# A change to a kernel

A Trainium2 kernel in raw Bass. Each change is traced through the code before it is run; then its result is given, and at the end why.

## The inputs

From the reference program:

~~~python
kernel_name = 'mk_xattn_seq_d4_seqx_r4_e2b37e'
~~~

The reference program's inputs, by name, type and shape:

~~~text
x: float32 [2, 1024, 256]
ctx_1024: float32 [2, 77, 256]
itok_BxS_0_255: int32 [2, 1024]
mask_Bx1x1xS2_if1: int32 [2, 1, 1, 77]
L0_xattn_w_qkv: float32 [256, 768]
L0_xattn_b_qkv: float32 [768]
L0_xattn_w_ckv: float32 [256, 512]
L0_xattn_b_ckv: float32 [512]
L0_xattn_g1: float32 [256]
L0_xattn_be1: float32 [256]
L0_xattn_g2: float32 [256]
L0_xattn_be2: float32 [256]
L0_xattn_gf: float32 [256]
L0_xattn_bf: float32 [256]
L0_xattn_w1: float32 [256, 1024]
L0_xattn_b1: float32 [1024]
L0_xattn_w2: float32 [1024, 256]
L0_xattn_b2: float32 [256]
L1_xattn_Wq: float32 [3, 256, 256]
L1_xattn_bq: float32 [3, 256]
L1_xattn_Wk: float32 [3, 256, 256]
L1_xattn_bk: float32 [3, 256]
L1_xattn_Wv: float32 [3, 256, 256]
L1_xattn_bv: float32 [3, 256]
L1_xattn_gamma: float32 [3, 256]
L1_xattn_beta: float32 [3, 256]
L1_xattn_Wff: float32 [3, 256, 256]
L1_xattn_bff: float32 [3, 256]
L2_xattn_gamma_q: float32 [256]
L2_xattn_gamma_kv: float32 [256]
L2_xattn_Wq: float32 [256, 256]
L2_xattn_Wk: float32 [256, 256]
L2_xattn_Wv: float32 [256, 256]
L2_xattn_Wo: float32 [256, 256]
L3_xattn_wv: float32 [16, 16]
L3_xattn_wk: float32 [16, 16]
L3_xattn_wq: float32 [16, 16]
L3_xattn_w_out: float32 [256, 256]
L3_xattn_b_out: float32 [256]
L3_xattn_g1: float32 [256]
L3_xattn_beta1: float32 [256]
L3_xattn_w_ff1: float32 [256, 1024]
L3_xattn_b_ff1: float32 [1024]
L3_xattn_w_ff2: float32 [1024, 256]
L3_xattn_b_ff2: float32 [256]
L3_xattn_g2: float32 [256]
L3_xattn_beta2: float32 [256]
~~~

## The kernel

This version passes the check below. Parts that the changes do not touch are left out, as marked.

~~~python
from contextlib import ExitStack
import concourse.bass as bass
from concourse import mybir
F32 = mybir.dt.float32
F32R = mybir.dt.float32r
BF16 = mybir.dt.bfloat16
I32 = mybir.dt.int32
ALU = mybir.AluOpType
ACT = mybir.ActivationFunctionType
AX = mybir.AxisListType
ds = bass.ds
B, T, D, F, SC = 2, 1024, 256, 1024, 77
P = 128
TOK = B * T
NT = TOK // P
TB = T // P
CH = 512
NC = TOK // CH
KT = D // P
# ... lines 20 to 22 left out
COLS = {"L0q": 0, "L0k": 2, "L0c": 4, "L0f": 6, "L1q": 14, "L1k": 20, "L3f": 26, "g1": 34, "be1": 36,
# ... lines 24 to 27 left out
NEG3_ROUND = -9.972771014849226e+19
# ... lines 29 to 34 left out
class LoadSems:
    def __init__(self, s):
        (self.x, self.w0, self.w1a, self.w1b, self.w1c, self.w2, self.w3, self.ctx, self.masks, self.cleared,
         self.out) = s[0:11]
        self.x_chunks = s[11:15]
class NormSems:
    def __init__(self, s):
        self.step, self.var_ready, self.std_ready, self.scale_ready, self.normed, self.weighted, self.finished = s
class TurnSems:
    def __init__(self, s):
        self.turned, self.taken = s
class SquareSems:
    def __init__(self, s):
        self.product2, self.taken2 = s
class FeedForwardSems:
    def __init__(self, s):
        self.hid_product, self.hid_ready, self.hid_high, self.hid_split, self.hid_used, self.added, \
            self.x_high, self.x_split = s
class SplitSems:
    def __init__(self, s):
        self.w_high, self.w_low = s
class ProjectSems:
    def __init__(self, s):
        self.product, self.evacuated, self.split, self.step, self.v_product, self.v_taken, self.v_ready = s[0:7]
        self.stored, self.v_stored, self.first_part = s[7:11], s[11:15], s[15]
class AttentionSems:
    def __init__(self, s):
        (self.s_ready, self.p_ready, self.gated, self.pv_tile, self.copied, self.chunk_ready, self.chunk_free,
         self.max_ready, self.max_split, self.cleared, self.summed, self.denominated, self.tile_summed,
         self.denominators_copied, self.first_rows) = s[0:15]
        self.loaded = s[15:22]
        self.rows_sent = s[22:25]
class WindowSems:
    def __init__(self, s):
        (self.ctx_moments, self.ctx_rooted, self.ctx_scaled, self.ctx_turned, self.ctx_taken, self.kv_product,
# ... lines 70 to 75 stand in the diff
class ContextSems:
    def __init__(self, s):
        self.key_product, self.keys_ready, self.value_product, self.values_ready, self.zeros_found = s
class LayerSems:
    def __init__(self, s):
        (self.turned, self.taken, self.f_product, self.f_taken, self.split, self.v_product, self.v_taken,
         self.v_ready, self.encoded, self.keyed, self.diagonal, self.scored, self.centred, self.raised, self.summed,
         self.weighed, self.p_turned, self.p_taken, self.valued, self.added) = s[0:20]
        self.stored, self.v_stored = s[20:24], s[24:28]
class FeatureItem:
    def __init__(self, mms, n, func, bias, reverse, dst):
        self.mms, self.n, self.func, self.bias, self.reverse, self.dst = mms, n, func, bias, reverse, dst
class ValueItem:
    def __init__(self, mms, p, row, g, dst):
        self.mms, self.p, self.row, self.g, self.dst = mms, p, row, g, dst
class KeyTile:
    def __init__(self, c, kind, j, diag, q0, first, last, index):
        self.c, self.kind, self.j, self.diag, self.q0 = c, kind, j, diag, q0
        self.first, self.last, self.index = first, last, index
class Attention:
    def __init__(self, dh, n, ctx, self_keys, causal, window, scale, masked, query_mask):
        self.dh, self.n, self.ctx, self.self, self.causal = dh, n, ctx, self_keys, causal
        self.window, self.scale, self.masked, self.query_mask = window, scale, masked, query_mask
class LayerItems:
    def __init__(self, features, values):
        self.features, self.values = features, values
class Weights:
    def __init__(self, qkv=None, ckv=None, w1=None, w2=None, out=None, bd=None):
        self.qkv, self.ckv, self.w1, self.w2, self.out, self.bd = qkv, ckv, w1, w2, out, bd
# ... lines 105 to 107 left out
def program(nc, ctx, a, out):
    def sb(name, shape, dt=F32):
        return ctx.enter_context(nc.sbuf_tensor(name, shape, dt))
    def lasting(prefix, n):
        return [ctx.enter_context(nc.semaphore(f"{prefix}_{i}")) for i in range(n)]
    sets = [[ctx.enter_context(nc.semaphore(f"set{r}_{i}")) for i in range(SEMAPHORES)] for r in range(3)]
    taken = {}
    def sems(stage, kind, count):
        n = taken.get(stage, 0)
        taken[stage] = n + count
        assert taken[stage] <= SEMAPHORES
        return kind(sets[stage % 3][n:n + count])
    def dram(name, shape, dt):
        return nc.dram_tensor(name, shape, dt, kind="Internal").ap()
    X = sb("x_res", [P, NT, D])
    Y = sb("y_tok", [P, NT * D])
    XT = sb("x_feat", [P, NT * D])
    WA = sb("w_even", [P, 6656])
    WB = sb("w_odd", [P, 4096])
    RA = sb("rows_even", [P, len(ROWS_L3) + 1, D])
    RB = sb("rows_odd", [P, len(ROWS_L1), D])
    STK = sb("stacks", [P, 2, 8192], F32R)
    VS = sb("v_group", [P, 2, 1152])
# ... lines 131 to 133 left out
    MB = sb("mask_rows", [P, TOK], BF16)
    COL = sb("cols", [P, NCOLS])
    CTXN = sb("ctx_tok", [P, B, D])
    CTXT = sb("ctx_feat", [P, KT, B * SC])
    ID = sb("ident", [P, P])
# ... lines 139 to 150 left out
    RS = sb("rstd", [P, NT])
# ... lines 152 to 155 left out
    MP = sb("neg_max_parts", [32, 3, 3, P], BF16)
# ... lines 157 to 160 left out
    KB = sb("key_bias", [P, NT])
    QM = sb("query_mask", [P, NT])
    KSUM = sb("key_sum", [P, NT])
    MI = sb("mask_int", [P, B * SC + B], I32)
# ... lines 165 to 167 left out
    PS = ctx.enter_context(nc.psum_tensor("banks", [P, 8, CH], F32))
    X2 = X[:, :, :].rearrange("p t d -> p (t d)")
    Y3 = Y[:, :].rearrange("p (t d) -> p t d", d=D)
    XTF = XT[:, :].rearrange("p (k n) -> p k n", k=KT)
# ... lines 172 to 178 left out
    V16 = dram("v16", (B, 4, P, 9, 128), F32)
# ... lines 180 to 182 left out
    def next_stage(e, who):
# ... lines 184 to 186 left out
        if who == "gpsimd":
            for sem in sets[(stages[who] - 1) % 3][0:taken.get(stages[who] - 1, 0)]:
                e.sem_clear(sem)
    def need(e, sem, value):
        if not (isinstance(value, int) and value <= 0):
            e.wait_ge(sem, value)
# ... lines 193 to 198 left out
    W3 = Weights(w1=wview(WA, 0, KT, F), w2=wview(WA, 2048, F // P, D), out=wview(WA, 4096, KT, D),
                         bd=[WA[:, 4608 + 128 * j:4608 + 128 * (j + 1)] for j in range(5)])
# ... lines 201 to 216 left out
    def load_more(e):
        for w, name in ((W0.w1, "w1"), (W0.w2, "w2")):
            e.dma_start(w, kp(a[name])).then_inc(ld.w1c, 16)
        e.dma_start(RB[:, :, :], a["rows1"].partition_broadcast(P)).then_inc(ld.w1a, 16)
# ... lines 221 to 227 left out
    def load_block3(e):
# ... lines 229 to 231 left out
        e.wait_ge(ld.cleared, 1)
        for j, n in enumerate("qkv"):
            for h in range(8):
                e.dma_start(W3.bd[j][16 * h:16 * h + 16, 16 * h:16 * h + 16], a["w3" + n]).then_inc(ld.w3, 16)
        e.dma_start(MI[:, 0:B * SC], a["mask"].rearrange("b s -> (b s)").partition_broadcast(P)).then_inc(ld.w3, 16)
        e.dma_start(MI[0:SC, B * SC:B * SC + B], a["mask"].rearrange("b s -> s b"), allow_slow_non_contiguous=True).then_inc(ld.w3, 16)
# ... lines 238 to 263 left out
    def ln(stage):
        return sems(stage, NormSems, 7)
# ... lines 266 to 269 left out
    def ln_steps(e, s, src, mode, eps, add=None, weighted=None, arrived=None):
        def statistics(c):
# ... lines 272 to 288 left out
            elif mode == "unbiased":
                e.tensor_scalar(VE[:, v], var, D / (D - 1.0), None, ALU.mult).then_inc(s.var_ready, 1)
            else:
                e.tensor_scalar(VE[:, v], var, eps, None, ALU.add).then_inc(s.var_ready, 1)
        def scales(c):
# ... lines 294 to 303 left out
            e.scalar_tensor_tensor(NB[:, v], MV[:, v, 0], -1.0, RS[:, v], ALU.mult, ALU.mult).then_inc(s.scale_ready, 1)
# ... lines 305 to 308 left out
    def ln_vector(e, s, src, mode, eps, add=None, weighted=None, arrived=None):
# ... lines 310 to 334 left out
    def ln_scalar(e, s, src, dst, mode, tn=None, cols=None):
# ... lines 336 to 342 left out
    def turn_chunk(e, s, c, src, ready=None):
# ... lines 344 to 351 left out
    def take_turned(e, s, c, cols=None):
        for k in range(KT):
            n = 2 * c + k
            scale, bias = cols or (None, None)
            e.wait_ge(s.turned, n + 1)
            e.activation(XTF[:, k, c * CH:(c + 1) * CH], PS[:, 4 + n % 4, :], ACT.Identity,
                         scale=1.0 if scale is None else COL[:, scale + k:scale + k + 1],
                         bias=0.0 if bias is None else COL[:, bias + k:bias + k + 1]).then_inc(s.taken, 1)
    def turn_tensor(e, s, src, ready=None):
        for c in range(NC):
            turn_chunk(e, s, c, src, ready)
    def turn_scalar(e, s, cols=None):
        for c in range(NC):
            take_turned(e, s, c, cols)
    def turn_square_tensor(e, tn, sq, w, src, ready=None):
# ... lines 367 to 372 left out
    def tokens(src3):
        return lambda t, k: src3[:, t, k * P:(k + 1) * P]
    def turn_ctx_tensor(e, s, src, ready=None, value=1):
# ... lines 376 to 403 left out
    def project_tensor(e, s, sections):
        for is_feature, it, i in in_order(sections):
            if is_feature:
                need(e, s.split, i - 3)
                for j, (l, r) in enumerate(it.mms):
                    m = e.matmul(PS[0:P, i % 4, 0:it.n], l, r, start=(j == 0), stop=(j == len(it.mms) - 1))
                m.then_inc(s.product, 1)
            else:
                need(e, s.v_taken, i - 3)
                for sl, mms in it.mms:
                    for j, (l, r) in enumerate(mms):
                        m = e.matmul(PS[0:it.p, 4 + i % 4, sl], l, r, start=(j == 0), stop=(j == len(mms) - 1))
                m.then_inc(s.v_product, 1)
    def project_scalar(e, s, sections, parts):
        for is_feature, it, i in in_order(sections):
            if not is_feature:
                continue
            e.wait_ge(s.product, i + 1)
            need(e, s.split, i - 1)
            e.activation(RBUF[:, i % 2, 0:it.n], PS[:, i % 4, 0:it.n], it.func, bias=it.bias).then_inc(s.evacuated, 1)
            if i >= 4:
                e.wait_ge(s.stored[i % 4], 16 * (i // 4))
            e.activation(part(parts, it, i, 0), PS[:, i % 4, 0:it.n], it.func, bias=it.bias).then_inc(s.first_part, 1)
    def project_vector(e, s, sections, parts, relu):
# ... lines 428 to 453 left out
        for is_feature, it, i in in_order(sections):
# ... lines 455 to 460 left out
            if parts == 3:
                p2, p3 = (part(parts, it, i, k) for k in (1, 2))
# ... lines 463 to 467 left out
    def project_sync(e, s, sections, parts, relu, A):
# ... lines 469 to 487 left out
        for number, (is_feature, it, i) in enumerate(in_order(sections)):
# ... lines 489 to 505 left out
    def project(stage):
        return sems(stage, ProjectSems, 16)
    def q_items(b, w, off, dst, bias, func, diag=False):
        its = []
        for half in range(T // CH):
            c = b * (T // CH) + half
            for m in range(KT):
                if diag:
                    mms = [(w, XTF[:, m, c * CH:(c + 1) * CH])]
                else:
                    mms = [(w[:, k, off + m * P:off + (m + 1) * P], XTF[:, k, c * CH:(c + 1) * CH]) for k in range(KT)]
                its.append(FeatureItem(
                    mms=mms, n=CH, func=func, bias=0.0 if bias is None else COL[:, bias + m:bias + m + 1],
                    reverse=dst is k3_dst, dst=dst(b, m)[:, :, half * CH:(half + 1) * CH]))
        return its
    def c_items(w, off, dst, bias, func, diag=False):
        its = []
        for m in range(KT):
            if diag:
                mms = [(w, CTXT[:, m, :])]
            else:
                mms = [(w[:, k, off + m * P:off + (m + 1) * P], CTXT[:, k, :]) for k in range(KT)]
            its.append(FeatureItem(
                mms=mms, n=B * SC, func=func, bias=0.0 if bias is None else COL[:, bias + m:bias + m + 1],
                reverse=dst is c3_dst, dst=dst(m)))
        return its
    q3_dst = lambda b, m: Q3[b * 2 + m].rearrange("k d h n -> (d h) k n")
    k3_dst = lambda b, m: K3[b * 2 + m].rearrange("k d h n -> (d h) k n")
    c3_dst = lambda m: C3[:, :, :, m].rearrange("k d h b n -> (d h) k (b n)")
# ... lines 535 to 537 left out
    def v_items(b, w, off, rowv, dst, ngroup, tile0):
        its = []
        for t in range(b * TB, (b + 1) * TB):
            mms = [(XTF[:, k, t * P:(t + 1) * P], w[:, k, off:off + D]) for k in range(KT)]
# ... lines 542 to 544 left out
    def vc_items(w, off, rowv, dst, ngroup, diag=False):
        its = []
        for b in range(B):
            lhs = [CTXT[:, k, b * SC:(b + 1) * SC] for k in range(KT)]
            if diag:
                mms = [(slice(k * P, (k + 1) * P), [(lhs[k], w)]) for k in range(KT)]
            else:
                mms = [(slice(0, D), [(lhs[k], w[:, k, off:off + D]) for k in range(KT)])]
            its.append(ValueItem(mms=mms, p=SC, row=rowv, g=ngroup,
                                       dst=dst[b, :, 0:SC, 0, :].rearrange("g p w -> p g w")))
        return its
    def attention(stage, dh, groups, ctx_keys=False, self_keys=False, causal=False, window=False, scale=1.0,
                  masked=False, query_mask=False, constants_kept=False, norm=None):
        A = Attention(dh=dh, n=groups, ctx=ctx_keys, self_keys=self_keys, causal=causal, window=window, scale=scale,
                            masked=masked, query_mask=query_mask)
        A.sums = dh == 64 and self_keys
        A.s = sems(stage, AttentionSems, 25)
        A.nh = 4 if dh == 16 else 2
        A.slots = (3 if self_keys else 7) if dh == 16 else (2 if self_keys else 3)
        A.turn = 3
        A.loop = False
        A.ahead = 1 if self_keys else 2
        A.pairs = A.nh // 2
        A.tiles = []
        for c in range(2):
# ... lines 570 to 572 left out
            for i, (kind, j) in enumerate(keys):
                diag = causal and kind == "self" and j >= 4 * c
                A.tiles.append(KeyTile(c=c, kind=kind, j=j, diag=diag, q0=P * (j - 4 * c) if diag else 0,
                                               first=i == 0, last=i == len(keys) - 1, index=len(A.tiles)))
        A.nt = len(A.tiles)
        A.nt0 = sum(t.c == 0 for t in A.tiles)
        A.steps = A.nt * A.pairs
        A.chunks = []
# ... lines 581 to 588 left out
        A.halved = self_keys and dh == 64
        A.norm = norm
        A.halves = [[i for i, (kind, h, of, _) in enumerate(A.chunks)
                     if (kind == "ctx" or of[0][0] < TB // 2) == (c == 0)] for c in range(2)]
        A.outs = ("E",) if dh == 16 else ("D", "E")
        A.parts = 3 if dh == 16 else 2
        A.work = [order(A, r) for r in range(-1, A.n + 1)]
        q_loads, kv_loads = (3, 4 * (ctx_keys + self_keys)) if dh == 16 else (3, 4)
        A.loads = q_loads + kv_loads * self_keys
        if dh == 64 and self_keys:
            A.loads = 4
        A.first_loads = (4 if dh == 16 else 7) * (not self_keys) + 4 * (dh == 64 and self_keys)
        A.constants_kept = constants_kept
        A.first_in_front = dh == 64
# ... lines 603 to 646 left out
        turn = sum(count(k + 1) for k in range(A.turn)) if A.loop else 0
# ... lines 648 to 672 left out
    STK1 = STK[:, :, :].rearrange("p u n -> p (u n)")
    VS1 = VS[:, :, :].rearrange("p u n -> p (u n)")
# ... lines 675 to 698 left out
    def load_group(e, A, g, u, pieces=(0, 1, 2, 3), cols=slice(0, T)):
# ... lines 700 to 733 left out
    def load_context(e, A, piece):
        sem = A.s.loaded[0]
        if piece == 3:
            V = V16 if A.dh == 16 else V64
            e.dma_start(VS1[0:SC, 0:A.n * P].rearrange("p (g w) -> p g w", g=A.n),
                        V.rearrange("b g p t w -> p (b g) t w")[0:SC, :, 0, :]).then_inc(sem, 16)
        elif A.dh == 16:
            k = slot16(A, 0)[1]
            row = sum(16 * (k1 - k0) for k0, k1 in K_RUNS[:piece])
            k0, k1 = K_RUNS[piece]
            e.dma_start(k[row:row + 16 * (k1 - k0), :, 0:SC],
                        C3[k0:k1].rearrange("k d h m b n -> (k d) (h m b) n")).then_inc(sem, 16)
        else:
            ka, kb = (x.bitcast(F32) for x in slot64(A, 0)[2:])
            dst, part = [(ka[0:64], 0), (ka[64:P], 0), (kb[0:64], 1)][piece]
            for b in range(B):
                e.dma_start(dst[:, 4 * b:4 * b + 4, 0:SC],
                            C2[part, :, b].rearrange("(h d) n -> d h n", d=64)).then_inc(sem, 16)
    LOAD_PIECES = 4
    def load_first(e, A, piece):
        load_group(e, A, 0, 0, (piece,))
# ... lines 755 to 809 left out
    def clear_slots(e, A):
        s = A.s
        if A.ctx:
            for u in range(A.slots if A.self else 1):
                fill(e, V_SLOTS[u][:, 0:P] if A.self else VS1[:, 0:A.n * P], 0.0)
        for u in range(0 if A.constants_kept else A.slots):
            if A.dh == 16:
                if A.self or u == 0:
                    k = slot16(A, u)[1]
                    fill(e, k[:, :, 0:P], 0.0)
                    fill(e, k[K16:K16 + M_ROWS, :, 0:SC], 1.0)
                if A.self:
                    fill(e, k[K16:K16 + M_ROWS, :, P:P + T], 1.0)
            else:
                qa, qb, ka, kb = (x.bitcast(F32) for x in slot64(A, u))
                fill(e, qb[64:96, :, :], 0.0)
                if A.self or u == 0:
                    if A.ctx:
                        fill(e, ka[:, :, :], 0.0)
                        fill(e, kb[0:64, :, :], 0.0)
                    fill(e, kb[64:96, :, :], 0.0)
                    fill(e, kb[64:66, :, 0:T if A.self else SC], 1.0)
        e.drain().then_inc(s.cleared, 1)
# ... lines 833 to 1234 left out
        scale, bias = cols or (None, None)
# ... lines 1236 to 1567 left out
    def context_tensor(e, s):
# ... lines 1569 to 1575 left out
        for b in range(B):
            for j in range(3):
                cols = slice(64 * j, 64 * j + P)
                o = PS[0:KROWS, 4 + b, j * P:(j + 1) * P]
                for k in range(KT):
                    e.matmul(o, REP[:, k, b, KROWS * j:KROWS * (j + 1)], W1[0]["v"][:, k, cols], start=k == 0, stop=False,
                             skip_group_check=True)
# ... lines 1583 to 1625 left out
        def add(table, key, use=True):
            if use:
                table[key] = len(table)
# ... lines 1629 to 1651 left out
    def layer_tensor(e, s, nm, l, front, items, A):
        turns, features, values = layer_numbers(front)
        depth = 1 if front else 2
        def turn(kind, c, src):
            for k in range(KT):
                n = turns[kind, c, k]
                need(e, s.taken, n - 1)
                for j in range(4):
                    m = e.transpose(PS[:, 2 + n % 2, j * P:(j + 1) * P], src[:, 4 * c + j, k * P:(k + 1) * P], ID[:, :])
                m.then_inc(s.turned, 1)
        def turn_mask(c):
# ... lines 1663 to 1665 left out
            for j in range(4):
                m = e.matmul(PS[:, 2 + n % 2, j * P:(j + 1) * P], ONEB[:, :], DK[:, j, :], start=True, stop=True,
                             skip_group_check=True)
# ... lines 1669 to 1765 left out
    def layer_scalar(e, s, nm, l, front):
        turns, features, values = layer_numbers(front)
        norm = -1 if front else 1
        def take(kind, c, cols=None):
            for k in range(KT):
                n = turns[kind, c, k]
                e.wait_ge(s.turned, n + 1)
                scale, bias = cols or (None, None)
                e.activation(XTF[:, k, c * CH:(c + 1) * CH], PS[:, 2 + n % 2, :], ACT.Identity,
                             scale=1.0 if scale is None else COL[:, scale + k:scale + k + 1],
                             bias=0.0 if bias is None else COL[:, bias + k:bias + k + 1]).then_inc(s.taken, 1)
        def take_mask(c):
            n = turns["mask", c, 0]
            e.wait_ge(s.turned, n + 1)
            e.activation(MB[:, c * CH:(c + 1) * CH], PS[:, 2 + n % 2, :], ACT.Copy).then_inc(s.taken, 1)
# ... lines 1781 to 1786 left out
        def take_projected(c, j):
# ... lines 1788 to 1793 left out
            if i >= 4:
                e.wait_ge(s.stored[i % 4], 16 * (i // 4))
            e.activation(LPART[i % 4][:, 0, :], PS[:, n % 2, :], ACT.Relu, bias=bias).then_inc(s.f_taken, 1)
        def raise_to(t):
            e.wait_ge(s.centred, t + 1)
            p = PROB[t % 2][:, 0:4 * SC]
            e.activation(p, p, ACT.Exp, scale=0.125).then_inc(s.raised, 1)
# ... lines 1801 to 1838 left out
    def layer_vector(e, s, nm, l, front, items, A):
# ... lines 1840 to 1849 left out
        def centre(t):
# ... lines 1851 to 1855 left out
            e.tensor_tensor(PROB[t % 2][:, 0:4 * SC].rearrange("p (h n) -> p h n", h=4), o,
                            MX[:, 0:4].unsqueeze(2).broadcast_to([P, 4, SC]), ALU.subtract).then_inc(s.centred, 1)
        def total(t):
# ... lines 1859 to 1864 left out
            e.tensor_scalar(weight(t), rec, QM[:, t:t + 1], None, ALU.mult).then_inc(s.summed, 1)
        def add(t):
            e.wait_ge(s.valued, t + 1)
            e.tensor_tensor(X[:, t, :], X[:, t, :], PS[:, 7, 0:D], ALU.add).then_inc(s.added, 1)
        def leaky(c, p):
# ... lines 1870 to 1872 left out
            e.wait_ge(s.v_product, n + 1)
            e.tensor_tensor(y, value_bank(front, n).rearrange("p (t d) -> p t d", t=2),
                            row(RB, ROWS_L1, f"bff{l}").unsqueeze(1).broadcast_to([P, 2, D]), ALU.add).then_inc(s.v_taken, 1)
# ... lines 1876 to 1888 left out
        def split(c, j):
            i = 4 * c + j
            e.wait_ge(s.f_taken, features["f", c, j] + 1)
            e.tensor_tensor(LPART[i % 4][:, 1, :], LBUF[:, i % 2, :], LPART[i % 4][:, 0, :].bitcast(F32), ALU.subtract)\
                .then_inc(s.split, 1)
        def value(c, j):
            n, i = values["v", c, j], 4 * c + j
            e.wait_ge(s.v_product, n + 1)
            if i >= 4:
                e.wait_ge(s.v_stored[i % 4], 16 * (i // 4))
            e.tensor_tensor(LVAL[i % 4], value_bank(front, n)[:, 0:D], items.values[c][j].row, ALU.add).then_inc(s.v_taken, 1)
# ... lines 1900 to 1912 left out
        for t in range(0 if front else 4, LSTEPS):
            c, i = divmod(t, 4)
            ok = lambda d: 0 <= c + d < NC
            if t == FIRST_PASS:
                e.memset(MXP[:, :], LOWEST)
                e.wait_ge(s.taken, turns["mask", 1, 0] + 1)
# ... lines 1919 to 1952 left out
    def layer_gpsimd(e, s, nm, l, front, A):
        turns, features, values = layer_numbers(front)
        norm = -1 if front else 1
        def weigh(t):
# ... lines 1957 to 1959 left out
            e.tensor_tensor(p, p, w, ALU.mult).then_inc(s.weighed, 1)
# ... lines 1961 to 1976 left out
        if not front:
            e.drain().then_inc(A.s.cleared, 1)
        for t in range(0 if front else 4, LSTEPS):
# ... lines 1980 to 1985 left out
            if front and t == 8:
                e.drain().then_inc(A.s.cleared, 1)
# ... lines 1988 to 1992 left out
            for n in weighed_now:
                e.wait_ge(nm.normed, n + 1)
                e.tensor_tensor(four(X, n), four(Y3, n), wide(row(RB, ROWS_L1, f"gamma{l}")), ALU.mult).then_inc(nm.weighted, 1)
    def layer_sync(e, s, items, A):
        for c in range(NC):
            for j in range(4):
                i = 4 * c + j
                if i == 8:
                    for u in range(4):
                        e.wait_ge(s.v_stored[u], 32)
                    e.wait_ge(A.s.cleared, 1)
                    load_group(e, A, 0, 0, (3,))
                e.wait_ge(s.split, i + 1)
                e.dma_start(items.features[c][j].dst, LPART[i % 4].bitcast(F32)).then_inc(s.stored[j], 16)
                e.wait_ge(s.v_ready, i + 1)
                e.dma_start(items.values[c][j].dst, LVAL[i % 4].rearrange("p (g w) -> p g w", g=2)).then_inc(s.v_stored[j], 16)
                if c in (1, 2) and j > 0:
                    if j == 1:
                        e.wait_ge(s.stored[0], 16 * c + 16)
                        e.wait_ge(s.stored[2], 16 * c)
                        e.wait_ge(A.s.cleared, 1)
                    load_group(e, A, 0, 0, (j - 1,), slice((c - 1) * CH, c * CH))
        send_first_rows(e, A, 0)
        for u in range(4):
            e.wait_ge(s.stored[u], 16 * NC)
            e.wait_ge(s.v_stored[u], 16 * NC)
    EPS_RMS, EPS_DEN = 1.1920929e-07, 1e-06
    UNITS = NT // 2
# ... lines 2021 to 2027 stand in the diff
    XU = XT[:, 0:1024].rearrange("p (s k n) -> p s k n", s=2, k=KT)
# ... lines 2029 to 2035 stand in the diff
    SW, WT = (OT[:, 2 * NH3 * i:2 * NH3 * (i + 1)] for i in range(2))
    WN = OT[:, 4 * NH3:8 * NH3].rearrange("p (s n) -> p s n", s=2)
    DEN = OT[:, 8 * NH3:8 * NH3 + 32].rearrange("p (t h) -> p t h", t=2)
# ... lines 2039 to 2042 left out
    def window_prepare_gpsimd(e):
        e.wait_ge(ld.w3, 16 * W3_LOADS)
        e.tensor_tensor(CTXG[0:SC], CTXN[0:SC, :, :], gkv[0:SC, :].unsqueeze(1).broadcast_to([SC, B, D]), ALU.mult)
        for j in range(2):
            e.tensor_copy(W3.bd[3 + j].rearrange("p (d h) -> p d h", h=8), W3.bd[j].rearrange("p (h d) -> p d h", h=8))
    def window_prepare_scalar(e, hot):
        e.wait_ge(ld.w2, 64)
        for k in range(KT):
            e.activation(WQ[:, k, :].rearrange("p (f h d) -> p f h d", f=KT, h=8), by_head(W2["q"][:, k, :]), ACT.Identity,
                         scale=COL[:, COLS["gq"] + k:COLS["gq"] + k + 1])
        e.wait_ge(ld.masks, 16)
        for j in range(NEAR):
            e.activation(HOT[0:SC, j, :], IDX[0:SC, :], ACT.Square, bias=SHIFT[0:SC, j:j + 1]).then_inc(hot.squared, 1)
# ... lines 2056 to 2062 stand in the diff
                for k in range(KT):
                    m = e.transpose(PS[:, 4, k * D + i * P:k * D + (i + 1) * P], X[:, 2 * u + i, k * P:(k + 1) * P], ID[:, :])
            m.then_inc(s.turned, 1)
        def queries(u):
            e.wait_ge(s.taken, u + 1)
            need(e, s.q_taken, u)
            for i in range(2):
                for k in range(KT):
                    m = e.matmul(PS[:, 5, i * D:(i + 1) * D], XU[:, u % 2, k, i * P:(i + 1) * P], WQ[:, k, :],
                                 start=k == 0, stop=k == KT - 1, skip_group_check=True)
            m.then_inc(s.q_product, 1)
        def gather(t, near, cols, done):
            for j in range(NEAR):
                for part in (KV_H, KV_L):
                    m = e.matmul(near[:, j, :], HOT[0:SC, j, t * P:(t + 1) * P], part[0:SC, t // TB, cols],
                                 start=part is KV_H, stop=part is KV_L, skip_group_check=True)
            m.then_inc(done, 1)
        def gather_keys(t):
            need(e, s.k_used, t)
            gather(t, K_NEAR, slice(0, D), s.k_gathered)
        def gather_values(t):
            need(e, s.v_taken, t)
            gather(t, V_NEAR, slice(D, 2 * D), s.v_gathered)
        def turn_back(u):
            e.wait_ge(s.summed, 2 * u + 2)
# ... lines 2088 to 2094 stand in the diff
            need(e, s.added, u)
            for i in range(2):
                for k in range(KT):
# ... lines 2098 to 2103 stand in the diff
        m.then_inc(s.ctx_turned, 1)
        turn(0)
        e.wait_ge(s.ctx_taken, 1)
        for b in range(B):
            for k in range(KT):
                e.matmul(PS[0:SC, b, 0:D], CTXGT[:, k, b * SC:(b + 1) * SC], by_head(W2["k"][:, k, :]),
                         start=k == 0, stop=k == KT - 1, skip_group_check=True)
            for k in range(KT):
                m = e.matmul(PS[0:SC, b, D:2 * D], CTXGT[:, k, b * SC:(b + 1) * SC], W2["v"][:, k, :],
                             start=k == 0, stop=k == KT - 1, skip_group_check=True)
# ... lines 2114 to 2139 stand in the diff
            e.activation(XU[:, u % 2], PS[:, 4, :].rearrange("p (k n) -> p k n", k=KT), ACT.Copy).then_inc(s.taken, 1)
        def root(c):
            e.wait_ge(s.moments, c + 1)
            e.activation(SD[:, 4 * c:4 * c + 4], VE[:, 4 * c:4 * c + 4], ACT.Sqrt, scale=16.0).then_inc(s.rooted, 1)
        def take_queries(u):
            e.wait_ge(s.q_product, u + 1)
            e.wait_ge(s.scaled, u // 2 + 1)
            need(e, s.k_used, 2 * u - 2)
            for i in range(2):
                m = e.activation(QU[:, u % 2, i, :], PS[:, 5, i * D:(i + 1) * D], ACT.Identity,
                                 scale=RS[:, 2 * u + i:2 * u + i + 1])
            m.then_inc(s.q_taken, 1)
        def take_values(t):
            e.wait_ge(s.v_gathered, t + 1)
            need(e, s.summed, t - 3)
            e.activation(VN[:, t // 2 % 2, t % 2], V_NEAR, ACT.Copy).then_inc(s.v_taken, 1)
        def take_back(u):
            e.wait_ge(s.o_turned, u + 1)
            need(e, s.o_product, u - 1)
            e.activation(OU[:, u % 2], PS[:, 6, :].rearrange("p (k n) -> p k n", k=KT), ACT.Copy).then_inc(s.o_taken, 1)
        e.wait_ge(s.ctx_turned, 1)
        e.activation(CTXGT.rearrange("p k (b n) -> p k b n", b=B),
                     PS[:, 6, :].rearrange("p (k b n) -> p k b n", k=KT, b=B)[:, :, :, 0:SC], ACT.Copy).then_inc(s.ctx_taken, 1)
# ... lines 2163 to 2167 left out
        e.wait_ge(s.ctx_scaled, 1)
        for b in range(B):
            e.activation(KV_H[0:SC, b, :], PS[0:SC, b, :], ACT.Identity, scale=RS[0:SC, 8 + b:9 + b])
            m = e.activation(KV_F[0:SC, b, :], PS[0:SC, b, :], ACT.Identity, scale=RS[0:SC, 8 + b:9 + b])
# ... lines 2172 to 2181 stand in the diff
            if u + 2 < UNITS:
# ... lines 2183 to 2191 stand in the diff
            e.drain()
            e.scalar_tensor_tensor(VE[0:p, v], VE[0:p, v], EPS_RMS, var, ALU.add, ALU.add).then_inc(done, 1)
        def moments(c):
            for t in range(4 * c, 4 * c + 4):
# ... lines 2196 to 2201 left out
        def scale(c):
            e.wait_ge(s.rooted, c + 1)
            e.reciprocal(RS[:, 4 * c:4 * c + 4], SD[:, 4 * c:4 * c + 4]).then_inc(s.scaled, 1)
        def score(t):
            u, i = divmod(t, 2)
            e.wait_ge(s.q_taken, u + 1)
            e.wait_ge(s.k_gathered, t + 1)
            e.tensor_tensor(QK[:, i], K_NEAR, QU[:, u % 2, i, :].unsqueeze(1).broadcast_to([P, NEAR, D]), ALU.mult)\
                .then_inc(s.k_used, 1)
            e.drain()
            e.tensor_reduce(SW[:, NH3 * i:NH3 * (i + 1)], QK[:, i].rearrange("p j (h d) -> p (j h) d", d=16), AX.X, ALU.add)
        def weigh(u):
# ... lines 2214 to 2224 left out
            e.tensor_tensor(WN[:, u % 2].rearrange("p (t j h) -> p t j h", t=2, j=NEAR), w,
                            DEN.unsqueeze(2).broadcast_to([P, 2, NEAR, 16]), ALU.mult).then_inc(s.weighed, 1)
        def add(u):
            e.wait_ge(s.o_product, u + 1)
            x = X[:, 2 * u:2 * u + 2, :]
            e.tensor_tensor(x, x, PS[:, 7, :].rearrange("p (t n) -> p t n", t=2), ALU.add).then_inc(s.added, 1)
# ... lines 2231 to 2236 left out
        mean_square(slice(8, 8 + B), SC, s.ctx_moments)
        moments(0)
        e.wait_ge(s.ctx_rooted, 1)
        e.reciprocal(RS[0:SC, 8:8 + B], SD[0:SC, 8:8 + B]).then_inc(s.ctx_scaled, 1)
# ... lines 2241 to 2271 stand in the diff
    ln1 = [ln(5), ln(7), ln(9)]
    at1 = [None] + [attention(4 + 2 * l, 64, 4, self_keys=True, scale=0.125, masked=True, query_mask=True,
# ... lines 2274 to 2291 stand in the diff
    sections0 = [(q_items(b, W0.qkv, 0, q3_dst, COLS["L0q"], ID_F) + q_items(b, W0.qkv, D, k3_dst, COLS["L0k"], ID_F),
                  v_items(b, W0.qkv, 2 * D, bv0, V16, 4, 1)) for b in range(B)]
    sections0[0] = (c_items(W0.ckv, 0, c3_dst, COLS["L0c"], ID_F) + sections0[0][0],
                    vc_items(W0.ckv, D, bcv0, V16, 4) + sections0[0][1])
    items1 = []
    for l in (1, 2):
        w, bv = W1[l], row(RB, ROWS_L1, f"bv{l}")
        q, k, v = [], [], []
        for b in range(B):
            q += q_items(b, w["q"], 0, q2_dst, COLS["L1q"] + 2 * l, RELU)
            k += q_items(b, w["k"], 0, k2_dst, COLS["L1k"] + 2 * l, RELU)
            v += v_items(b, w["v"], 0, bv, V64, 2, 0)
# ... lines 2304 to 2311 stand in the diff
    block = ctx.enter_context(nc.Block())
    @block.sync
    def _(e):
        nxt = lambda: next_stage(e, "sync")
# ... lines 2316 to 2337 left out
        attention_sync(e, at1[2])
        load_block2(e)
        nxt()
        e.dma_start(IDX, a["idx"].rearrange("b t -> (b t)").partition_broadcast(P)).then_inc(ld.masks, 16)
# ... lines 2342 to 2350 stand in the diff
        o = out.rearrange("b (t p) d -> p (b t) d", p=P)
        for c in range(NC):
            e.wait_ge(ln3o.finished, c + 1)
# ... lines 2354 to 2356 left out
    def _(e):
        nxt = lambda: next_stage(e, "gpsimd")
# ... lines 2359 to 2369 left out
        e.memset(WA[:, 4608:4992], 0.0).then_inc(ld.cleared, 1)
# ... lines 2371 to 2373 left out
        nxt()
        attention_gpsimd(e, at1[2])
        nxt()
# ... lines 2377 to 2386 stand in the diff
    @block.tensor
    def _(e):
        nxt = lambda: next_stage(e, "tensor")
        nxt()
        turn_ctx_tensor(e, tn0c, CTXN)
        turn_tensor(e, tn0, tokens(Y3), ln0.normed)
        nxt()
        project_tensor(e, p0, sections0)
# ... lines 2395 to 2397 left out
        first_ffn_tensor(e, ff0, sp0, cx, ln0f, tn0f)
# ... lines 2399 to 2403 left out
        layer_tensor(e, ly[1], ln1[1], 1, False, items1[1], at1[2])
        nxt()
        attention_tensor(e, at1[2])
# ... lines 2407 to 2417 stand in the diff
        last_ffn_tensor(e, ff3, sp3, tn3o, sq3, ln3, tn3f)
    @block.scalar
    def _(e):
        nxt = lambda: next_stage(e, "scalar")
# ... lines 2422 to 2425 left out
        project_scalar(e, p0, sections0, 3)
# ... lines 2427 to 2442 left out
            square_root(e, ln1[2], c)
            normalise(e, ln1[2], c, X, Y3, "unbiased")
        for c in range(2, NC):
# ... lines 2446 to 2456 stand in the diff
        last_ffn_scalar(e, ff3, sp3, tn3o, sq3, ln3, tn3f, ln3o)
    @block.vector
    def _(e):
        nxt = lambda: next_stage(e, "vector")
# ... lines 2461 to 2463 left out
        project_vector(e, p0, sections0, 3, False)
# ... lines 2465 to 2467 left out
        first_ffn_vector(e, ff0, cx, ln02, ln0f)
# ... lines 2469 to 2473 left out
        layer_vector(e, ly[1], ln1[1], 1, False, items1[1], at1[2])
        nxt()
        attention_vector(e, at1[2])
# ... lines 2477 to 2488 stand in the diff
        last_ffn_vector(e, ff3, sq3, ln3, ln3o)
def kernel(**inputs):
    import numpy as np
# ... lines 2492 to 2526 left out
~~~

## The check

Each version is built for the chip and then run in the instruction-level simulator with its race detector on. The run must end, and the outputs must be finite and agree with the reference within bounds. A version can fail by a data race, a semaphore race, a deadlock, NaN or inf, wrong values, a read of memory that it has not written, or a refusal by the build. The simulator fills memory that was never written with NaN and refuses most reads of bytes that still belong to an earlier tile.

## Change 1, to the kernel above

~~~diff
--- before.py
+++ after.py
@@ -70,6 +70,10 @@
          self.kv_copied, self.kv_split, self.moments, self.rooted, self.scaled, self.turned, self.taken, self.q_product,
          self.q_taken, self.k_gathered, self.k_used, self.v_gathered, self.v_taken, self.weighed, self.summed,
          self.o_turned, self.o_taken, self.o_product, self.added) = s
+class QuerySems:
+    def __init__(self, s):
+        self.x_turned, self.x_taken, self.product, self.taken, self.split, self.v_product, self.v_taken, self.v_stored = s[0:8]
+        self.stored = s[8:11]
 class HotSems:
     def __init__(self, s):
         self.squared, = s
@@ -2021,7 +2025,7 @@
     NEAR = 3
     HOT = STK[:, 1, 0:NEAR * TOK].rearrange("p (j n) -> p j n", j=NEAR)
     IDX = VS[:, :, :].rearrange("p u n -> p (u n)")[:, 0:TOK].bitcast(I32)
-    KV_H, KV_L = (STK[:, 0, 1024 * i:1024 * (i + 1)].rearrange("p (b n) -> p b n", b=B) for i in range(2))
+    KV_H, KV_L = (STK1[:, 14336 + 1024 * i:14336 + 1024 * (i + 1)].rearrange("p (b n) -> p b n", b=B) for i in range(2))
     CTXG = RB[:, 0:B, :]
     WQ = RB[:, 3:3 + KT, :]
     CTXGT = SCR[:, 0:KT * B * SC].rearrange("p (k n) -> p k n", k=KT)
@@ -2029,7 +2033,12 @@
     OU = XT[:, 1024:2048].rearrange("p (s k n) -> p s k n", s=2, k=KT)
     QU = XT[:, 2048:3072].rearrange("p (s t n) -> p s t n", s=2, t=2)
     KV_F = XT[:, 3072:4096].rearrange("p (b n) -> p b n", b=B)
-    SUM = VS[:, :, :].rearrange("p u n -> p (u n)")[:, 0:3 * 2 * D].rearrange("p (s t n) -> p s t n", s=3, t=2)
+    SUM = [x.rearrange("p (t n) -> p t n", t=2) for x in (VS1[:, 1024:1536], VS1[:, 1536:2048], WB[:, 1536:2048])]
+    XQ = WA[:, 5248:6272].rearrange("p (k n) -> p k n", k=KT)
+    QF = Y[:, 0:1024].rearrange("p (s n) -> p s n", s=2)
+    RBF = RB[:, :, :].rearrange("p r n -> p (r n)")
+    QP = [x.bitcast(BF16).rearrange("p (k n) -> p k n", k=3) for x in (RBF[:, 1280:2048], RBF[:, 2048:2816], XT[:, 3072:3840])]
+    VC = [WA[:, 5248 + CH * b:5248 + CH * (b + 1)] for b in range(B)]
     QK = WB[:, 0:2 * NEAR * D].rearrange("p (s j n) -> p s j n", s=2, j=NEAR)
     VN = Y[:, 1024:1024 + 4 * NEAR * D].rearrange("p (s t j n) -> p s t j n", s=2, t=2, j=NEAR)
     NH3 = NEAR * 16
@@ -2056,7 +2065,12 @@
         for j in range(NEAR):
             e.wait_ge(hot.squared, j + 1)
             e.activation(HOT[0:SC, j, :], HOT[0:SC, j, :].bitcast(F32), ACT.Relu, scale=-1.0, bias=1.0)
-    def window_tensor(e, s):
+    def query_banks(c):
+        return ((4, 4), (5, 5)) if c < 2 else ((0, 1), (2, 3))
+    def query_part(i, k):
+        it = query_items[i]
+        return QP[i % 3][:, 2 - k if it.reverse else k, 0:it.n]
+    def window_tensor(e, s, z):
         def turn(u):
             need(e, s.taken, u)
             for i in range(2):
@@ -2088,7 +2102,7 @@
             need(e, s.o_taken, u)
             for i in range(2):
                 for k in range(KT):
-                    m = e.transpose(PS[:, 6, k * D + i * P:k * D + (i + 1) * P], SUM[:, u % 3, i, k * P:(k + 1) * P], ID[:, :])
+                    m = e.transpose(PS[:, 6, k * D + i * P:k * D + (i + 1) * P], SUM[u % 3][:, i, k * P:(k + 1) * P], ID[:, :])
             m.then_inc(s.o_turned, 1)
         def project_out(u):
             e.wait_ge(s.o_taken, u + 1)
@@ -2098,6 +2112,38 @@
                     m = e.matmul(PS[:, 7, i * D:(i + 1) * D], OU[:, u % 2, k, i * P:(i + 1) * P], W2["o"][:, k, :],
                                  start=k == 0, stop=k == KT - 1, skip_group_check=True)
             m.then_inc(s.o_product, 1)
+        def contexts():
+            for i in range(KT):
+                (l, r), = query_items[i].mms
+                m = e.matmul(PS[:, 7, 256 * i:256 * i + B * SC], l, r, start=True, stop=True, skip_group_check=True)
+                m.then_inc(z.product, 1)
+            for b, it in enumerate(context_values):
+                for sl, mms in it.mms:
+                    (l, r), = mms
+                    m = e.matmul(PS[0:it.p, 2 + b, sl], l, r, start=True, stop=True, skip_group_check=True)
+                m.then_inc(z.v_product, 1)
+        def turn_queries(c, k):
+            n = 2 * c + k
+            bank = query_banks(c)[0][k]
+            e.wait_ge(s.added, 2 * c + 2)
+            if n == 0:
+                e.wait_ge(s.taken, UNITS)
+            if c == 2:
+                e.wait_ge(s.k_used, NT)
+            need(e, z.x_taken, n if c < 2 else n - 1 if c == 3 else 0)
+            for j in range(4):
+                m = e.transpose(PS[:, bank, j * P:(j + 1) * P], X[:, 4 * c + j, k * P:(k + 1) * P], ID[:, :])
+            m.then_inc(z.x_turned, 1)
+        def new_queries(c, m):
+            n = 2 * c + m
+            bank = query_banks(c)[1][m]
+            if n == 0:
+                e.wait_ge(s.q_taken, UNITS)
+            if c == 2:
+                e.wait_ge(s.v_taken, NT)
+            e.wait_ge(z.x_taken, n + 1)
+            need(e, z.taken, KT + n if c < 2 else KT + n - 1 if c == 3 else 0)
+            e.matmul(PS[:, bank, :], W3.bd[3], XQ[:, m, :], start=True, stop=True).then_inc(z.product, 1)
         for b in range(B):
             for k in range(KT):
                 m = e.transpose(PS[:, 6, (k * B + b) * P:(k * B + b) * P + SC], CTXG[0:SC, b, k * P:(k + 1) * P], ID[0:SC, 0:SC])
@@ -2114,26 +2160,68 @@
         m.then_inc(s.kv_product, 1)
         queries(0)
         turn(1)
+        contexts()
         e.wait_ge(s.kv_split, 1)
+        e.wait_ge(z.v_taken, B)
         for u in range(UNITS):
             gather_keys(2 * u)
             gather_values(2 * u)
             if u + 1 < UNITS:
                 queries(u + 1)
+            else:
+                new_queries(0, 0)
             gather_keys(2 * u + 1)
             gather_values(2 * u + 1)
             if u + 2 < UNITS:
                 turn(u + 2)
+            elif u == UNITS - 2:
+                turn_queries(0, 0)
+            else:
+                turn_queries(1, 0)
             if u > 2:
                 project_out(u - 3)
             if u > 1:
                 turn_back(u - 2)
+            if u == UNITS - 2:
+                turn_queries(0, 1)
+        new_queries(0, 1)
+        turn_queries(1, 1)
         project_out(UNITS - 3)
         turn_back(UNITS - 2)
+        new_queries(1, 0)
         project_out(UNITS - 2)
         turn_back(UNITS - 1)
+        new_queries(1, 1)
+        for k in range(KT):
+            turn_queries(2, k)
         project_out(UNITS - 1)
-    def window_scalar(e, s):
+        for m in range(KT):
+            new_queries(2, m)
+        for k in range(KT):
+            turn_queries(3, k)
+        for m in range(KT):
+            new_queries(3, m)
+    def window_scalar(e, s, z):
+        def evaluate(i):
+            it = query_items[i]
+            e.wait_ge(z.product, max(i + 1, KT))
+            need(e, z.split, i - 1)
+            if i < KT:
+                o = PS[:, 7, 256 * i:256 * i + it.n]
+            else:
+                c, m = divmod(i - KT, 2)
+                o = PS[:, query_banks(c)[1][m], :]
+            e.activation(QF[:, i % 2, 0:it.n], o, ACT.Copy)
+            if i >= 3:
+                e.wait_ge(z.stored[i % 3], 16 * (i // 3))
+            e.activation(query_part(i, 0), o, ACT.Copy).then_inc(z.taken, 1)
+        def take_turned_queries(c, k):
+            n = 2 * c + k
+            e.wait_ge(z.x_turned, n + 1)
+            need(e, z.product, KT + n - 1 if c > 0 else 0)
+            if n == 0:
+                e.wait_ge(z.v_stored, 16 * B)
+            e.activation(XQ[:, k, :], PS[:, query_banks(c)[0][k], :], ACT.Copy).then_inc(z.x_taken, 1)
         def take(u):
             e.wait_ge(s.turned, u + 1)
             need(e, s.q_product, u - 1)
@@ -2172,10 +2260,16 @@
         m.then_inc(s.kv_copied, 1)
         take_queries(0)
         take(1)
+        for i in range(KT):
+            evaluate(i)
         for u in range(UNITS):
             take_values(2 * u)
+            if u == UNITS - 1:
+                take_turned_queries(0, 1)
             if u + 1 < UNITS:
                 take_queries(u + 1)
+            else:
+                evaluate(KT)
             take_values(2 * u + 1)
             if u % 2 == 0 and u // 2 + 1 < NC:
                 root(u // 2 + 1)
@@ -2183,9 +2277,34 @@
                 take(u + 2)
             if u > 1:
                 take_back(u - 2)
+            if u >= UNITS - 2:
+                take_turned_queries(u - UNITS + 2, 0)
+        evaluate(KT + 1)
+        take_turned_queries(1, 1)
         take_back(UNITS - 2)
+        evaluate(KT + 2)
         take_back(UNITS - 1)
-    def window_vector(e, s):
+        evaluate(KT + 3)
+        for c in (2, 3):
+            for k in range(KT):
+                take_turned_queries(c, k)
+            for m in range(KT):
+                evaluate(KT + 2 * c + m)
+    def window_vector(e, s, z):
+        def split(i):
+            r = QF[:, i % 2, 0:query_items[i].n]
+            e.wait_ge(z.taken, i + 1)
+            e.tensor_tensor(r, r, query_part(i, 0), ALU.subtract)
+            e.drain()
+            e.tensor_copy(query_part(i, 1), r)
+            e.drain()
+            e.tensor_tensor(query_part(i, 2), r, query_part(i, 1), ALU.subtract).then_inc(z.split, 1)
+        def context_value(b):
+            it = context_values[b]
+            e.wait_ge(z.v_product, b + 1)
+            dst = VC[b][0:it.p, :].rearrange("p (h w) -> p h w", w=32)[:, :, 0:16]
+            src = PS[0:it.p, 2 + b, 0:D].rearrange("p (h w) -> p h w", h=16)
+            e.tensor_copy(dst, src).then_inc(z.v_taken, 1)
         def mean_square(v, p, done):
             mean, var = MV[0:p, v, 0], MV[0:p, v, 1]
             e.tensor_tensor(VE[0:p, v], mean, mean, ALU.mult)
@@ -2241,31 +2360,74 @@
         scale(0)
         e.wait_ge(s.kv_copied, 1)
         e.tensor_tensor(KV_L[0:SC], KV_F[0:SC], KV_H[0:SC].bitcast(F32), ALU.subtract).then_inc(s.kv_split, 1)
+        for v in VC:
+            e.memset(v, 1.0)
+        e.drain()
+        for b in range(B):
+            context_value(b)
         for u in range(UNITS):
             score(2 * u)
             score(2 * u + 1)
             weigh(u)
+            if u < KT:
+                split(u)
+            if u == KT:
+                e.tensor_scalar(MB[:, 0:B * SC], MI[:, 0:B * SC], 0.0, NEG3_ROUND, ALU.is_equal, ALU.mult)
+                e.tensor_scalar(KB[0:SC, 0:B], MI[0:SC, B * SC:B * SC + B], 0.0, NEG3_ROUND / 16, ALU.is_equal, ALU.mult)
             if u % 2 == 0 and u // 2 + 1 < NC:
                 moments(u // 2 + 1)
             if u > 2:
                 add(u - 3)
             if u % 2 == 0 and u // 2 + 1 < NC:
                 scale(u // 2 + 1)
-        for u in range(UNITS - 3, UNITS):
-            add(u)
+        split(KT)
+        add(UNITS - 3)
+        split(KT + 1)
+        add(UNITS - 2)
+        split(KT + 2)
+        split(KT + 3)
+        add(UNITS - 1)
+        for i in range(KT + 4, KT + 2 * NC):
+            split(i)
     def window_gpsimd(e, s):
         for t in range(NT):
             u, i = divmod(t, 2)
             e.wait_ge(s.weighed, u + 1)
             e.wait_ge(s.v_taken, t + 1)
             need(e, s.o_turned, u - 2)
-            v, o = VN[:, u % 2, i], SUM[:, u % 3, i, :]
+            v, o = VN[:, u % 2, i], SUM[u % 3][:, i, :]
             vh = v.rearrange("p j (h d) -> p (j h) d", d=16)
             e.tensor_tensor(vh, vh, WN[:, u % 2, NH3 * i:NH3 * (i + 1)].unsqueeze(2).broadcast_to([P, NH3, 16]), ALU.mult)
             e.drain()
             e.tensor_tensor(o, v[:, 0, :], v[:, 1, :], ALU.add)
             e.drain()
             e.tensor_tensor(o, o, v[:, 2, :], ALU.add).then_inc(s.summed, 1)
+    def window_sync(e, z, A):
+        def store(i):
+            it = query_items[i]
+            e.wait_ge(z.split, i + 1)
+            e.dma_start(it.dst, QP[i % 3][:, :, 0:it.n]).then_inc(z.stored[i % 3], 16)
+        for b, it in enumerate(context_values):
+            e.wait_ge(z.v_taken, b + 1)
+            e.dma_start(it.dst, VC[b][0:it.p, :].rearrange("p (g w) -> p g w", g=it.g)).then_inc(z.v_stored, 16)
+        for i in range(KT):
+            store(i)
+        e.wait_ge(A.s.cleared, 1)
+        e.wait_ge(z.v_stored, 16 * B)
+        load_context(e, A, 3)
+        for i in range(KT):
+            e.wait_ge(z.stored[i], 16)
+        for piece in range(3):
+            load_context(e, A, piece)
+        for i in range(KT, KT + 2 * NC):
+            if i == KT + 4:
+                for u in range(3):
+                    e.wait_ge(z.stored[u], 32)
+                for piece in range(3):
+                    load_first(e, A, piece)
+            store(i)
+        for u in range(3):
+            e.wait_ge(z.stored[u], 64 if u == 0 else 48)
     turn = lambda n: sems(n, TurnSems, 2)
     sq = lambda n: sems(n, SquareSems, 2)
     ff = lambda n: sems(n, FeedForwardSems, 8)
@@ -2274,18 +2436,18 @@
                               constants_kept=l == 2, norm=ln1[l]) for l in (1, 2)]
     ly = [sems(5 + 2 * l, LayerSems, 28) for l in (0, 1)]
     at0 = attention(3, 16, 8, ctx_keys=True, self_keys=True, causal=True, scale=0.25)
-    at3 = attention(13, 16, 8, ctx_keys=True, scale=0.0625, masked=True)
-    p0, p3 = project(2), project(12)
-    wd, hot = sems(10, WindowSems, 25), sems(9, HotSems, 1)
+    at3 = attention(11, 16, 8, ctx_keys=True, scale=0.0625, masked=True)
+    p0 = project(2)
+    wd, hot, wq = sems(10, WindowSems, 25), sems(9, HotSems, 1), sems(10, QuerySems, 11)
     cx = sems(4, ContextSems, 5)
     ln0, ln02, ln0f = ln(1), ln(4), ln(4)
-    ln3, ln3o = ln(14), ln(14)
+    ln3, ln3o = ln(12), ln(12)
     tn0, tn0c, tn0f = turn(1), turn(1), turn(4)
     tn1f, sq1 = turn(9), sq(9)
-    tn3, tn3o, tn3f = turn(11), turn(14), turn(14)
-    sq3 = sq(14)
-    ff0, ff3 = ff(4), ff(14)
-    sp0, sp3 = sems(4, SplitSems, 2), sems(14, SplitSems, 2)
+    tn3o, tn3f = turn(12), turn(12)
+    sq3 = sq(12)
+    ff0, ff3 = ff(4), ff(12)
+    sp0, sp3 = sems(4, SplitSems, 2), sems(12, SplitSems, 2)
     W0_FF, W3_FF = WA[:, 2560:6656], WA[:, 0:4096]
     ID_F, RELU = ACT.Identity, ACT.Relu
     bv0, bcv0 = row(RA, ROWS_L0, "bv"), row(RA, ROWS_L0, "bcv")
@@ -2304,8 +2466,8 @@
         items1.append(LayerItems(features=[q[2 * c:2 * c + 2] + k[2 * c:2 * c + 2] for c in range(NC)],
                                  values=[v[4 * c:4 * c + 4] for c in range(NC)]))
     q = [q_items(b, W3.bd[3], 0, q3_dst, None, ID_F, diag=True) for b in range(B)]
-    sections3 = [(c_items(W3.bd[4], 0, c3_dst, None, ID_F, diag=True), vc_items(W3.bd[2], 0, None, V16, 4, diag=True)),
-                 (q[0], []), (q[1], [])]
+    query_items = c_items(W3.bd[4], 0, c3_dst, None, ID_F, diag=True) + q[0] + q[1]
+    context_values = vc_items(W3.bd[2], 0, None, V16, 4, diag=True)
     r3 = lambda n: RA[:, ROWS_L3.index(n), :]
     gkv = RA[:, len(ROWS_L3), :]
     col = lambda scale, bias, l=0: (COLS[scale] + 2 * l, None if bias is None else COLS[bias] + 2 * l)
@@ -2342,9 +2504,7 @@
         nxt()
         e.wait_ge(ld.w2, 64)
         e.wait_ge(ld.w3, 16 * W3_LOADS)
-        nxt()
-        nxt()
-        project_sync(e, p3, sections3, 3, False, at3)
+        window_sync(e, wq, at3)
         nxt()
         attention_sync(e, at3)
         nxt()
@@ -2377,10 +2537,8 @@
         ln_gpsimd(e, ln1[2], Y3, row(RB, ROWS_L1, "gamma2"), X)
         window_prepare_gpsimd(e)
         nxt()
+        clear_slots(e, at3)
         window_gpsimd(e, wd)
-        nxt()
-        nxt()
-        clear_slots(e, at3)
         nxt()
         nxt()
         last_ffn_gpsimd(e, sp3, ln3, ln3o)
@@ -2407,11 +2565,7 @@
         nxt()
         turn_square_tensor(e, tn1f, sq1, W1[2]["f"], tokens(Y3), ln1[2].normed)
         nxt()
-        window_tensor(e, wd)
-        nxt()
-        turn_tensor(e, tn3, tokens(X))
-        nxt()
-        project_tensor(e, p3, sections3)
+        window_tensor(e, wd, wq)
         nxt()
         attention_tensor(e, at3)
         nxt()
@@ -2446,11 +2600,7 @@
             take_turned(e, tn1f, c, col("gamma", "beta", 2))
         window_prepare_scalar(e, hot)
         nxt()
-        window_scalar(e, wd)
-        nxt()
-        turn_scalar(e, tn3)
-        nxt()
-        project_scalar(e, p3, sections3, 3)
+        window_scalar(e, wd, wq)
         nxt()
         attention_scalar(e, at3)
         nxt()
@@ -2477,12 +2627,7 @@
         nxt()
         last_norm_vector(e, ln1[2], sq1)
         nxt()
-        window_vector(e, wd)
-        nxt()
-        e.tensor_scalar(MB[:, 0:B * SC], MI[:, 0:B * SC], 0.0, NEG3_ROUND, ALU.is_equal, ALU.mult)
-        e.tensor_scalar(KB[0:SC, 0:B], MI[0:SC, B * SC:B * SC + B], 0.0, NEG3_ROUND / 16, ALU.is_equal, ALU.mult)
-        nxt()
-        project_vector(e, p3, sections3, 3, False)
+        window_vector(e, wd, wq)
         nxt()
         attention_vector(e, at3)
         nxt()
~~~

### Trace

1. The hunks in order.
- `QuerySems`: 8 + 3 = 11 semaphores.
- `KV_H, KV_L` move from STK words 0:2048 to 14336:16384.
- `SUM` becomes VS1 1024:1536, VS1 1536:2048 and WB 1536:2048. New views are `XQ` and `VC` (both WA 5248:6272), `QF` (Y 0:1024) and `QP` (RB words 1280:2816, XT 3072:3840).
- `window_tensor`: new context and query products, and the transposes for the queries, in banks 0-5 and 7.
- `window_scalar`: `evaluate`, `take_turned_queries`.
- `window_vector`: `split`, `context_value`, masks.
- `window_gpsimd`: `SUM[u % 3]`. `window_sync`: stores and first loads.
- Stages: at3 13 to 11, last block 14 to 12, stages 11 and 12 of the old numbering gone; per-engine calls follow.

2. Semaphore counts. Stage 10 takes WindowSems 25 + QuerySems 11 = 36. Stages 5 and 7 of the passing code take 7 + 28 = 35. `assert taken[stage] <= SEMAPHORES` depends on a constant in a left-out line; 36 is one above the largest printed total. Nothing printed refuses it. Stage 12: ln 14, turn 4, sq 2, ff 8, split 2 = 30, as before.

3. Do all engines still agree on stages? Sync, tensor, scalar and vector each lose two `nxt()` and keep one before attention and one before the last part. Gpsimd runs clear and window, then `nxt()`, `nxt()`, last FFN: 10, 11, 12. Stage 11 uses set 2, last used by stage 8; its increments on `cleared` and `loaded` during stage 10 follow gpsimd's clear of that earlier set. The body of `next_stage` is partly left out, but at1[2] (stage 8) is likewise cleared and loaded from stage 7.

4. Memory. HOT covers STK words 8192:14336, and KV now 14336:16384, so they are disjoint. at3's K slot and Q slot 0 are now filled in stage 10; `slot16` is left out. Sizes: Q slot 4 x 1024 BF16 = 2048 words, seven of them 14336, and K 32 x 128 BF16 = 2048, total 16384. KV would be hit only if K or Q slot 0 lay last; no printed line says so. `fill(VS1[:, 0:A.n * P])` is words 0:1024; SUM starts at 1024. IDX, which overlaps both, was read in stage 9.

5. Other overlaps. QK ends at WB 1536, where SUM[2] starts; 512 words fit 2 x 256. WQ ends at RB 5 x 256 = 1280, where QP[0] starts. Each QP is 768 words = 1536 BF16 = 3 x 512. VN starts at Y 1024, after QF. bd ends at WA 4608 + 640 = 5248. QP[2] overlaps KV_F: `evaluate(2)` runs in scalar's u=7, after `take_queries(7)` needed `k_used` 12, which vector increments after its KV_L subtraction. VC against XQ: `e.wait_ge(z.v_stored, 16 * B)` before the first XQ write closes it. The W2, SCR and OT placements are left out.

6. First trips. Tensor issues `contexts()` after `turn(1)`: bank 7 columns 0:154 and 256:410, then banks 2 and 3. The kv product sits in banks 0 and 1. Could scalar read bank 7 while item 1 is being written? `max(i + 1, KT)` makes even item 0 wait for product 2. Could `project_out(0)` write bank 7 too early? It waits for `o_taken` 1, produced by `take_back(0)`, after both evaluations on scalar's queue, which the Trainium skill gives as strict FIFO. Banks 2 and 3: `e.wait_ge(z.v_taken, B)` precedes every gather. Vector sets VC to 1.0, drains, copies 16 of each 32 columns; 16 heads x 32 = 512 matches 4 groups x 128.

7. Split. Does `z.taken` cover QF too? Both activations are on one FIFO queue and the increment is on the second. `split` subtracts part 0 in place, drains, copies part 1, drains, writes part 2. QF slot i%2 is reused after `z.split >= i-1`, which covers item i-2. QP slot i%3 is reused after `stored[i % 3] >= 16*(i//3)`: item 3 needs stored[0] 16, item 6 needs 32, item 9 needs 48. No later DMA on that semaphore can be in flight, as it needs this very evaluation. `reverse` puts part k at 2-k.

8. Tail deadlock question. At u=6, `turn_queries(0, 0)` needs added 2 (vector's u=4) and taken 8 (`take(7)`, scalar's u=5). `turn_queries(0, 1)` needs x_taken 1, produced at the end of scalar's u=6 after `take_back(4)`; tensor's `turn_back(4)` is already issued. At u=7, `new_queries(0, 0)` needs q_taken 8, x_taken 1, taken 2: all met. `turn_queries(1, 0)` needs added 4 and x_taken 2; the latter comes after `take_values(14)`, whose gather is before it. `evaluate(2)` needs product 3: met.

9. After the loop. `new_queries(0, 1)` needs taken 3 (`evaluate(2)`). `turn_queries(1, 1)` needs x_taken 3, after `take_back(5)`: met by `turn_back(5)` in u=7. `project_out(5)` needs o_taken 6. `evaluate(3)` needs split 2, done at vector's u=1. `take_turned_queries(1, 1)` needs product 4, then `take_back(6)`. `new_queries(1, 0)` needs taken 4. `project_out(6)` needs o_taken 7 and added 6; vector has run split(2), add(5). `evaluate(4)` needs split 3. `new_queries(1, 1)` needs taken 5, issued before `take_back(7)`. `evaluate(5)` needs split 4 and stored[2] 16: sync stores item 2 after its context loads, which need only `cleared` and finished stores. `project_out(7)` needs added 7; vector does add(6) before split(4), split(5). No cycle.

10. Chunks 2 and 3. Banks 0 and 1 are reused after k_used 16, banks 2 and 3 after v_taken 16. The `K_NEAR` and `V_NEAR` definitions are left out, but these waits cover every gathered tile if `K_NEAR` lies in banks 0 and 1 and `V_NEAR` in banks 2 and 3. `turn_queries(3, 0)`: x_taken 5 covers (2,0), same bank 0; (3,1) needs 6. `new_queries(3, 0)`: taken 2 + 6 - 1 = 7 covers item 6, bank 2; (3,1) needs 8. XQ: `take_turned_queries(2, 0)` needs product 5 = item 4, the last reader of XQ[0]; (3,0) needs 7 = item 6. In chunks 0 and 1, banks 4 and 5 are released by x_taken n and taken KT+n. X is final when transposed: chunk c waits for added 2c+2. Vector's splits are 0, 1, 2, 3, 4, 5, then 6 to 9, matching ten items.

11. Sync. V loads after v_stored 32 and `cleared`. K loads after stored[0] and stored[1] reach 16, items 0 and 1. Batch 0 queries are items 2 to 5; at i=6 all three sems must be 32, two items each. Last: items 0, 3, 6, 9 give 64 and the others 48, matching the code. `loaded[0]` gets 4 context increments, the value of `first_loads`, plus the pieces 0 to 2 matching `q_loads` 3. The two mask operations read MI, whose loads were waited for through `ld.w3` in stage 9.

12. Weighing. No fault follows from a printed line. The riskiest new access is scalar and tensor sharing XQ and banks 4 and 5 inside the window; `need(e, z.product, KT + n - 1 ...)`, `need(e, z.x_taken, n ...)` and `need(e, z.taken, KT + n ...)` close the reuse from one item to the next. What remains is the left-out semaphore limit, the `slot16` layout, the `K_NEAR` and `V_NEAR` banks and `next_stage`. The forecast is a pass.

Verdict before the run: it passes the check (chance of passing: 80 in 100).

### Result

The version passed the check. It also gave the right result on a Trainium2 chip.

## Why change 1 passed

A near version failed with a data race:

~~~text
PsumBankConflict: PSUM bank conflict (core 0): Activation READ(banks) and the earlier PE WRITE(banks) both use PSUM bank 7, partitions 0-31, and nothing orders them: the earlier instruction is PE instruction #4430 and engine Activation is only synchronized with PE instructions through #4429.
Prior Instruction I-8224 :  PE Matmult out=[dt.float32@banks_set+3840:[[4096, 128], [1, 154]]] in=[dt.float32@ctx_feat_set+154:[[308, 128], [1, 154]], dt.float32@w_even_set+5120:[[6656, 128], [1, 128]]] start_tensor_calc=True stop_tensor_calc=True tile_size=(128, 128) tile_position=(0, 0)  update:S[set1_27]++1
[cut]
~~~

From that version to this one:

~~~diff
--- before.py
+++ after.py
@@ -2205,5 +2205,5 @@
         def evaluate(i):
             it = query_items[i]
-            e.wait_ge(z.product, i + 1)
+            e.wait_ge(z.product, max(i + 1, KT))
             need(e, z.split, i - 1)
             if i < KT:
~~~

The tight place is PSUM bank 7 in `contexts()`. Both context products go there: item 0 to columns 0:154, item 1 to columns 256:410, each with its own `then_inc(z.product, 1)`. A PE write and an Activation read of one bank and quadrant must be ordered even when their columns differ; the Trainium skill's PSUM page says so, and the message enforces it.

The line that keeps it right is `e.wait_ge(z.product, max(i + 1, KT))`. With KT = 2, `evaluate(0)` waits for both products, so no matmul into bank 7 is outstanding when Activation reads it.

The near version waited for `i + 1`, which is 1 for item 0. Its message shows this: Activation is synchronized with PE only through #4429, while #4430 still writes bank 7. The printed write at `banks_set+3840` is 7 x 512 + 256, the second context product, with operand `ctx_feat_set+154`, the second half of CTXT.

For i of 1 and above, `max(i + 1, KT)` equals `i + 1`, so only item 0 differed. The later query products go to banks 5, 2 and 3. The next PE write to bank 7, `project_out(0)`, needs `s.o_taken` 1, which `take_back(0)` gives after both evaluations on the same FIFO queue.

The trace in hindsight. The forecast was right. Step 6 decided it: it asked whether Activation could read bank 7 while item 1 is written and closed that with `max(i + 1, KT)`, the exact line the near version lacks.

Step 9 holds: `need(e, z.split, i - 1)` gives 2 for i = 3, and `evaluate(KT + 1)` runs before `take_turned_queries(1, 1)`, as it says. It leaves out that `evaluate(3)` also waits for `z.stored[0]` 16; sync's `store(0)` needs only split 1, so the order still has no cycle.

Steps 2, 3, 4 and 10 rested partly on left-out lines: `SEMAPHORES`, `next_stage`, `slot16`, and the `K_NEAR` and `V_NEAR` banks. The pass settles for the checker that 36 semaphores fit and that these orders and layouts hold.

To carry over. When two matmuls with separate semaphore increments write different columns of one PSUM bank and quadrant, and the second does not wait for the read of the first, check that the first read by another engine waits for the last of those writes, not just for its own product.
